# Start-up, output path and tail of the conditioned FFN kernel: finer first loads and splits, per-chunk output semaphores, chunked last store

A Trainium2 kernel in raw Bass, reviewed for correctness before it was run.

## The reference

~~~python
import numpy as np
import jax
import jax.numpy as jnp
def _softmax(x, axis=-1):
    return jax.nn.softmax(x, axis=axis)
def _gelu(x):
    return jax.nn.gelu(x, approximate=True)
def _silu(x):
    return jax.nn.silu(x)
def _sigmoid(x):
    return jax.nn.sigmoid(x)
def _layernorm(x, axis=-1, eps=1e-05):
    m = jnp.mean(x, axis=axis, keepdims=True)
    v = jnp.var(x, axis=axis, keepdims=True)
    return (x - m) / jnp.sqrt(v + eps)
def _scatter_add(tgt, idx, src, axis=0):
    return tgt.at[idx].add(src)
def _segment_sum(src, seg, n):
    return jax.ops.segment_sum(src, seg, n)
kernel_name = 'mk_adaln_ffn_d1_seqx_r4_26e5df'
def setup_inputs(seed: int=0):
    np.random.seed(seed)
    _w = jnp.asarray
    def _rec_inputs():
        import jax
        import jax.numpy as jnp
        _rk = jax.random.key(seed)
        x = -7.109e-05 + 0.9999 * jax.random.normal(jax.random.fold_in(_rk, 1), (128, 64, 1024), jnp.float32)
        _lenS = 64 - jax.random.randint(jax.random.fold_in(_rk, 7), (128,), 0, max(1, 64 // 4) + 1, jnp.int32)
        _lenS2 = 64 - jax.random.randint(jax.random.fold_in(_rk, 8), (128,), 0, max(1, 64 // 4) + 1, jnp.int32)
        itok_B_0_15 = jax.random.randint(jax.random.fold_in(_rk, 11), (128,), 0, 16, jnp.int32)
        return (x, itok_B_0_15)
    x, itok_B_0_15 = _rec_inputs()
    def _L0_cond_setup():
        import jax, jax.numpy as jnp
        import numpy as np
        B, C, T = (64, 64, 1024)
        S, D = (16, 64)
        key = jax.random.key(seed)
        k1, k2, k3 = jax.random.split(key, 3)
        x = jax.random.normal(k1, (B, C, T), dtype=jnp.float32)
        condition = jax.random.randint(k2, (B,), 0, S, dtype=jnp.int64)
        bound = float(np.sqrt(6.0 / C))
        weights = jax.random.uniform(k3, (S, C, D), dtype=jnp.float32, minval=-bound, maxval=bound)
        return {'x': x, 'condition': condition, 'weights': weights}
    _L0_cond_all = _L0_cond_setup()
    _L0_cond_in = {k: v for k, v in _L0_cond_all.items() if k in ('weights',)}
    del _L0_cond_all
    def _L0_ffn_setup():
        import jax, jax.numpy as jnp
        import numpy as np
        BATCH, TOK, DIM, OUT = (4, 512, 1024, 1024)
        E, R, TOP_K = (8, 16, 2)
        SCALING = 16.0 / R
        key = jax.random.key(seed)
        ks = jax.random.split(key, 6)
        return {'x': jax.random.normal(ks[0], (BATCH, TOK, DIM), dtype=jnp.float32), 'W_base': jax.random.normal(ks[1], (OUT, DIM), dtype=jnp.float32) / np.sqrt(DIM), 'b_base': jax.random.normal(ks[2], (OUT,), dtype=jnp.float32) * 0.01, 'W_gate': jax.random.normal(ks[3], (E, DIM), dtype=jnp.float32) * 0.01, 'A': jax.random.normal(ks[4], (E, R, DIM), dtype=jnp.float32) / np.sqrt(DIM), 'B': jax.random.normal(ks[5], (OUT, OUT // OUT * R * 0 + R), dtype=jnp.float32)[None].repeat(E, 0) * 0.0 + jax.random.normal(ks[5], (E, OUT, R), dtype=jnp.float32) * 0.02}
    _L0_ffn_all = _L0_ffn_setup()
    _L0_ffn_in = {k: v for k, v in _L0_ffn_all.items() if k in ('W_base', 'b_base', 'W_gate', 'A', 'B')}
    del _L0_ffn_all
    return {'x': x, 'itok_B_0_15': itok_B_0_15, 'L0_cond_weights': _L0_cond_in['weights'], 'L0_ffn_W_base': _L0_ffn_in['W_base'], 'L0_ffn_b_base': _L0_ffn_in['b_base'], 'L0_ffn_W_gate': _L0_ffn_in['W_gate'], 'L0_ffn_A': _L0_ffn_in['A'], 'L0_ffn_B': _L0_ffn_in['B']}
def reference(x, itok_B_0_15, L0_cond_weights, L0_ffn_W_base, L0_ffn_b_base, L0_ffn_W_gate, L0_ffn_A, L0_ffn_B):
    import jax
    import jax.numpy as jnp
    def _L0_cond_ref(x, condition, weights):
        import jax, jax.numpy as jnp
        import numpy as np
        B, C, T = (64, 64, 1024)
        S, D = (16, 64)
        W = weights[condition]
        return jnp.einsum('bct,bcd->bdt', x, W)
    def _L0_ffn_ref(x, W_base, b_base, W_gate, A, B):
        import jax, jax.numpy as jnp
        import numpy as np
        BATCH, TOK, DIM, OUT = (4, 512, 1024, 1024)
        E, R, TOP_K = (8, 16, 2)
        SCALING = 16.0 / R
        result = jnp.einsum('bnd,od->bno', x, W_base) + b_base
        logits = jnp.einsum('bnd,ed->bne', x, W_gate)
        probs = jax.nn.softmax(logits.astype(jnp.float32), axis=-1)
        top_p, top_i = jax.lax.top_k(probs, TOP_K)
        top_p = top_p / jnp.sum(top_p, axis=-1, keepdims=True)
        top_p = top_p.astype(x.dtype)
        route_w = jnp.sum(jax.nn.one_hot(top_i, E, dtype=x.dtype) * top_p[..., None], axis=-2)
        h = jnp.einsum('bnd,erd->bner', x, A)
        hw = h * route_w[..., None]
        delta = jnp.einsum('bner,eor->bno', hw, B)
        return result + delta * SCALING
    x = x + _L0_ffn_ref(_L0_cond_ref(x, itok_B_0_15, L0_cond_weights), L0_ffn_W_base, L0_ffn_b_base, L0_ffn_W_gate, L0_ffn_A, L0_ffn_B)
    return x
_drawn_inputs = setup_inputs
def setup_inputs(seed=0):
    import zlib
    import numpy as np
    out = dict(_drawn_inputs(seed))
    spreads = {}
    factors = {'L0_ffn_b_base': 8.0}
    for name, (base, spread) in spreads.items():
        noise = np.random.default_rng([zlib.crc32(name.encode()), seed]).standard_normal(out[name].shape)
        drawn = base * np.exp(spread * noise) if base else spread * noise
        out[name] = jnp.asarray(drawn.astype(out[name].dtype))
    for name, factor in factors.items():
        out[name] = (out[name] * factor).astype(out[name].dtype)
    return out
~~~

## The kernel before

This version passed the check below.

~~~python
from contextlib import ExitStack
import concourse.bass as bass
from concourse import mybir
F32 = mybir.dt.float32
F32R = mybir.dt.float32r
I32 = mybir.dt.int32
U32 = mybir.dt.uint32
ALU = mybir.AluOpType
ACT = mybir.ActivationFunctionType
P = 128
BANK = 512
BASE_COLS = [256, 384, 384]
PIECE = 2
def adaln_ffn(nc, x, x_t, cond, cond_w, w_t, b_t, b_base, out):
    ROWS, T = x.shape
    C, S, D = cond_w.shape
    ER, O = b_t.shape
    COLS = w_t.shape[1]
    HG = COLS - O
    E = HG - ER
    R = ER // E
    TILES = ROWS // P
    KT = T // P
    PAIRS = TILES // 2
    CHUNKS = len(BASE_COLS)
    PIECES = KT // PIECE
    width = [n + HG * (c == 0) for c, n in enumerate(BASE_COLS)]
    at = [sum(width[:c]) for c in range(CHUNKS)]
    base_at = [sum(BASE_COLS[:c]) for c in range(CHUNKS)]
    H_AT = BASE_COLS[0]
    L_AT = H_AT + ER
    assert C == D == P // 2 and ER == P and E == 8 and sum(BASE_COLS) == O and max(width) <= BANK
    with ExitStack() as ctx:
        def sb(name, shape, dt=F32):
            return ctx.enter_context(nc.sbuf_tensor(name, shape, dt))
        def psum(name):
            return ctx.enter_context(nc.psum_tensor(name, [P, BANK], F32))
        def sem(name):
            return ctx.enter_context(nc.semaphore(name))
        cond_sb = sb("cond_sb", [1, cond.shape[1]], I32)
        table_raw = sb("table_raw", [P, S, D])
        table = sb("table", [P, S, 2, D], F32R)
        w_raw = sb("w_raw", [P, KT, COLS])
        w_hi = sb("w_hi", [P, KT, COLS], F32R)
        w_lo = sb("w_lo", [P, KT, COLS], F32R)
        b_raw = sb("b_raw", [P, O])
        b_hi = sb("b_hi", [P, O], F32R)
        b_lo = sb("b_lo", [P, O], F32R)
        bias = sb("bias", [P, O])
        ident = sb("ident", [P, P])
        expert = sb("expert", [P, E])
        xt_sb = [sb(f"xt_sb{s}", [P, KT, P]) for s in range(2)]
        x_hi = [sb(f"x_hi{s}", [P, KT, P], F32R) for s in range(2)]
        x_lo = [sb(f"x_lo{s}", [P, KT, P], F32R) for s in range(2)]
        mix = [sb(f"mix{s}", [P, 2, P], F32R) for s in range(2)]
        o_sb = [sb(f"o_sb{s}", [P, O]) for s in range(2)]
        z_hi = sb("z_hi", [P, COLS], F32R)
        z_lo = sb("z_lo", [P, COLS], F32R)
        h_sb = sb("h_sb", [P, ER])
        top = sb("top", [P, 8])
        top_at = sb("top_at", [P, 8], U32)
        top_atf = sb("top_atf", [P, 2])
        neg_top = sb("neg_top", [P, 1])
        e2 = sb("e2", [P, 2])
        e_sum = sb("e_sum", [P, 1])
        e_inv = sb("e_inv", [P, 1])
        w2 = sb("w2", [P, 2])
        pick = sb("pick", [P, 2, E])
        route = sb("route", [P, E])
        hw = sb("hw", [P, ER])
        hwt_hi = sb("hwt_hi", [P, P], F32R)
        hwt_lo = sb("hwt_lo", [P, P], F32R)
        ps_z = [psum(f"ps_z{c}") for c in range(CHUNKS)]
        ps_out = [psum(f"ps_out{c}") for c in range(CHUNKS)]
        ps_hwt = psum("ps_hwt")
        s_cond_in = sem("cond_in")
        s_table_in = sem("table_in")
        s_b_in = sem("b_in")
        s_bias_in = sem("bias_in")
        s_w_in = [[sem(f"w_in{c}_{j}") for j in range(PIECES)] for c in range(CHUNKS)]
        s_mix_clear = sem("mix_clear")
        s_ident = sem("ident_made")
        s_iota = sem("iota_made")
        s_table_hi = sem("table_hi_made")
        s_table_lo = sem("table_lo_made")
        s_w_hi = sem("w_hi_made")
        s_w_lo = sem("w_lo_made")
        s_b_hi = sem("b_hi_made")
        s_b_lo = sem("b_lo_made")
        s_xt_in = [sem(f"xt_in{s}") for s in range(2)]
        s_x_in = [sem(f"x_in{s}") for s in range(2)]
        s_stored = [sem(f"stored{s}") for s in range(2)]
        s_x_hi = sem("x_hi_ready")
        s_x_lo = sem("x_lo_ready")
        s_mix = sem("mix_ready")
        s_z = sem("z_summed")
        s_z_hi = sem("z_hi_ready")
        s_z_lo = sem("z_lo_ready")
        s_mixed0 = sem("chunk0_mixed")
        s_h = sem("h_copied")
        s_top = sem("top_ready")
        s_top_at = sem("top_at_ready")
        s_top_atf = sem("top_atf_ready")
        s_neg_top = sem("neg_top_ready")
        s_e = sem("exp_ready")
        s_e_inv = sem("e_inv_ready")
        s_w2 = sem("w2_ready")
        s_pick = sem("pick_ready")
        s_route = sem("route_ready")
        s_hw = sem("hw_ready")
        s_hwt = sem("hwt_ready")
        s_hwt_hi = sem("hwt_hi_ready")
        s_hwt_lo = sem("hwt_lo_ready")
        s_out_mm = sem("out_summed")
        s_res = sem("residual_ready")
        s_out = sem("out_ready")
        def tiles(engine, step):
            for slot in range(2):
                step(0, slot)
            with engine.Fori(1, PAIRS - 1) as g:
                for slot in range(2):
                    step(g, slot)
            for slot in range(2):
                step(PAIRS - 1, slot)
        def first_pair(g):
            return isinstance(g, int) and g == 0
        def first(g, slot):
            return first_pair(g) and slot == 0
        def last(g, slot):
            return isinstance(g, int) and g == PAIRS - 1 and slot == 1
        def last_pair(g):
            return isinstance(g, int) and g == PAIRS - 1
        def cols(c):
            return slice(at[c], at[c] + width[c])
        block = ctx.enter_context(nc.Block())
        @block.sync
        def _(sp):
            w_src = w_t.rearrange("(k p) n -> p k n", p=P)
            def load_w(c, j):
                ks = slice(j * PIECE, (j + 1) * PIECE)
                sp.dma_start(w_raw[:, ks, cols(c)], w_src[:, ks, cols(c)]).then_inc(s_w_in[c][j], 16)
            sp.dma_start(xt_sb[0][:], x_t[0]).then_inc(s_xt_in[0], 16)
            for c in range(CHUNKS):
                for j in range(PIECES):
                    load_w(c, j)
                if c == 0:
                    sp.dma_start(xt_sb[1][:], x_t[1]).then_inc(s_xt_in[1], 16)
            sp.dma_start(o_sb[0][:], x[0:P, :]).then_inc(s_x_in[0], 16)
            sp.dma_start(o_sb[1][:], x[P:2 * P, :]).then_inc(s_x_in[1], 16)
            def load_xt(i, slot):
                sp.wait_ge(s_x_lo, i - 1)
                sp.dma_start(xt_sb[slot][:], x_t[bass.ds(i, 1)].rearrange("a p k r -> (a p) k r"))\
                    .then_inc(s_xt_in[slot], 16)
            def load_x(i, slot, stores):
                sp.wait_ge(s_stored[slot], stores * 16)
                sp.dma_start(o_sb[slot][:], x[bass.ds(i * P, P), :]).then_inc(s_x_in[slot], 16)
            def store(i, slot):
                sp.wait_ge(s_out, i * CHUNKS + CHUNKS)
                sp.dma_start(out[bass.ds(i * P, P), :], o_sb[slot][:]).then_inc(s_stored[slot], 16)
            load_xt(2, 0)
            load_xt(3, 1)
            store(0, 0)
            load_x(2, 0, 1)
            with sp.Fori(1, PAIRS - 1) as g:
                load_xt(g * 2 + 2, 0)
                store(g * 2 - 1, 1)
                load_x(g * 2 + 1, 1, g)
                load_xt(g * 2 + 3, 1)
                store(g * 2, 0)
                load_x(g * 2 + 2, 0, g + 1)
            store(TILES - 3, 1)
            load_x(TILES - 1, 1, PAIRS - 1)
            store(TILES - 2, 0)
            store(TILES - 1, 1)
            for slot in range(2):
                sp.wait_ge(s_stored[slot], 16 * PAIRS)
        @block.gpsimd
        def _(pool):
            for slot in range(2):
                pool.memset(mix[slot][:].bitcast(F32), 0.0).then_inc(s_mix_clear, 1)
            pool.memset(ident[:], 0.0).then_inc(s_mix_clear, 1)
            pool.iota(expert[:], [[1, E]], base=0, channel_multiplier=0,
                      allow_small_or_imprecise_dtypes=True).then_inc(s_iota, 1)
            pool.wait_ge(s_mix_clear, 3)
            pool.affine_select(out=ident[:], in_=ident[:], compare_op=ALU.not_equal, fill=1.0, base=0,
                               pattern=[[-1, P]], channel_multiplier=1).then_inc(s_ident, 1)
            def split_x(i, slot):
                pool.wait_ge(s_x_hi, i + 1)
                pool.tensor_tensor(x_lo[slot][:], xt_sb[slot][:], x_hi[slot][:].bitcast(F32),
                                   ALU.subtract).then_inc(s_x_lo, 1)
            pool.wait_ge(s_ident, 1)
            split_x(0, 0)
            pool.wait_ge(s_cond_in, 16)
            def step(g, slot):
                i = g * 2 + slot
                c = [pool.value_load(cond_sb[0:1, bass.ds(i * 2 + b, 1)], min_val=0, max_val=S - 1)
                     for b in range(2)]
                if first(g, slot):
                    pool.wait_ge(s_x_lo, 1)
                    pool.wait_ge(s_table_lo, 1)
                else:
                    pool.wait_ge(s_res, i)
                if not first_pair(g):
                    pool.wait_ge(s_out_mm, i - 1)
                for b in range(2):
                    part = slice(b * C, (b + 1) * C)
                    if b == 1:
                        pool.wait_ge(s_mix, 2 * i + 1)
                    pool.tensor_copy(mix[slot][part, :, b * D:(b + 1) * D],
                                     table[part, bass.ds(c[b], 1), :, :].rearrange("p a h d -> p (a h) d"))\
                        .then_inc(s_mix, 1)
                pool.wait_ge(s_mix, 2 * i + 2)
                if not last(g, slot):
                    split_x(i + 1, 1 - slot)
                if first(g, slot):
                    pool.wait_ge(s_bias_in, 16)
                pool.wait_ge(s_x_in[slot], (g + 1) * 16)
                pool.tensor_tensor(o_sb[slot][:], o_sb[slot][:], bias[:], ALU.add).then_inc(s_res, 1)
            tiles(pool, step)
        @block.scalar
        def _(act):
            act.dma_start(cond_sb[:], cond).then_inc(s_cond_in, 16)
            for b in range(2):
                act.dma_start(table_raw[b * C:(b + 1) * C], cond_w).then_inc(s_table_in, 16)
            act.dma_start(b_raw[:], b_t).then_inc(s_b_in, 16)
            act.dma_start(bias[:], b_base.to_broadcast([P, O])).then_inc(s_bias_in, 16)
            def w_top(c):
                for j in range(PIECES):
                    ks = slice(j * PIECE, (j + 1) * PIECE)
                    act.wait_ge(s_w_in[c][j], 16)
                    act.copy(w_hi[:, ks, cols(c)], w_raw[:, ks, cols(c)]).then_inc(s_w_hi, 1)
            def x_top(i, slot, loads, fresh=False):
                act.wait_ge(s_xt_in[slot], loads * 16)
                if not fresh:
                    act.wait_ge(s_z, i * CHUNKS - CHUNKS)
                act.copy(x_hi[slot][:], xt_sb[slot][:]).then_inc(s_x_hi, 1)
            def z_top(g, slot, c):
                i = g * 2 + slot
                if not first(g, slot):
                    act.wait_ge(s_mixed0 if c == 0 else s_out_mm, i)
                act.wait_ge(s_z, i * CHUNKS + c + 1)
                act.copy(z_hi[:, cols(c)], ps_z[c][:, 0:width[c]]).then_inc(s_z_hi, 1)
            def hwt_top(i):
                act.wait_ge(s_hwt, i + 1)
                act.copy(hwt_hi[:], ps_hwt[:, 0:P]).then_inc(s_hwt_hi, 1)
            x_top(0, 0, 1, fresh=True)
            w_top(0)
            act.wait_ge(s_table_in, 32)
            act.copy(table[:, :, 0, :], table_raw[:]).then_inc(s_table_hi, 1)
            def step(g, slot):
                i = g * 2 + slot
                if not first(g, slot):
                    hwt_top(i - 1)
                else:
                    w_top(1)
                z_top(g, slot, 0)
                if not last(g, slot):
                    x_top(i + 1, 1 - slot, g + slot + 1, fresh=first(g, slot))
                if first(g, slot):
                    w_top(2)
                    act.wait_ge(s_b_in, 16)
                    act.copy(b_hi[:], b_raw[:]).then_inc(s_b_hi, 1)
                z_top(g, slot, 1)
                act.wait_ge(s_neg_top, i + 1)
                act.activation(e2[:], top[:, 0:2], ACT.Exp, bias=neg_top[:], accum_out=e_sum[:]).then_inc(s_e, 1)
                z_top(g, slot, 2)
            tiles(act, step)
            hwt_top(TILES - 1)
        @block.vector
        def _(dve):
            def w_rest(c):
                for j in range(PIECES):
                    ks = slice(j * PIECE, (j + 1) * PIECE)
                    dve.wait_ge(s_w_hi, c * PIECES + j + 1)
                    dve.tensor_tensor(w_lo[:, ks, cols(c)], w_raw[:, ks, cols(c)],
                                      w_hi[:, ks, cols(c)].bitcast(F32), ALU.subtract).then_inc(s_w_lo, 1)
            def z_rest(i, c):
                dve.wait_ge(s_z_hi, i * CHUNKS + c + 1)
                dve.tensor_tensor(z_lo[:, cols(c)], ps_z[c][:, 0:width[c]], z_hi[:, cols(c)].bitcast(F32),
                                  ALU.subtract).then_inc(s_z_lo, 1)
            def hwt_rest(i):
                dve.wait_ge(s_hwt_hi, i + 1)
                dve.tensor_tensor(hwt_lo[:], ps_hwt[:, 0:P], hwt_hi[:].bitcast(F32),
                                  ALU.subtract).then_inc(s_hwt_lo, 1)
            def output(i, slot):
                dve.wait_ge(s_res, i + 1)
                dve.wait_ge(s_out_mm, i + 1)
                for c in range(CHUNKS):
                    part = slice(base_at[c], base_at[c] + BASE_COLS[c])
                    dve.tensor_tensor(o_sb[slot][:, part], ps_out[c][:, 0:BASE_COLS[c]], o_sb[slot][:, part],
                                      ALU.add).then_inc(s_out, 1)
            def gate(i):
                h, logits = ps_out[0][:, H_AT:L_AT], ps_out[0][:, L_AT:L_AT + E]
                dve.tensor_copy(h_sb[:], h).then_inc(s_h, 1)
                dve.max(top[:], logits).then_inc(s_top, 1)
                dve.wait_ge(s_top, i + 1)
                dve.tensor_scalar(neg_top[:], top[:, 0:1], -1.0, None, ALU.mult).then_inc(s_neg_top, 1)
                dve.max_index(top_at[:], top[:], logits).then_inc(s_top_at, 1)
                dve.wait_ge(s_top_at, i + 1)
                dve.tensor_copy(top_atf[:], top_at[:, 0:2]).then_inc(s_top_atf, 1)
                dve.wait_ge(s_e, i + 1)
                dve.reciprocal(e_inv[:], e_sum[:]).then_inc(s_e_inv, 1)
                dve.wait_ge(s_e_inv, i + 1)
                dve.tensor_scalar(w2[:], e2[:], e_inv[:], None, ALU.mult).then_inc(s_w2, 1)
                dve.wait_ge(s_top_atf, i + 1)
                dve.wait_ge(s_w2, i + 1)
                for j in range(2):
                    dve.tensor_scalar(pick[:, j, :], expert[:], top_atf[:, j:j + 1], w2[:, j:j + 1],
                                      ALU.is_equal, ALU.mult).then_inc(s_pick, 1)
                dve.wait_ge(s_pick, 2 * i + 2)
                dve.tensor_tensor(route[:], pick[:, 0, :], pick[:, 1, :], ALU.add).then_inc(s_route, 1)
                dve.wait_ge(s_h, i + 1)
                dve.wait_ge(s_route, i + 1)
                dve.tensor_tensor(hw[:].rearrange("p (e r) -> p e r", e=E), h_sb[:].rearrange("p (e r) -> p e r", e=E),
                                  route[:].unsqueeze(2).to_broadcast([P, E, R]), ALU.mult).then_inc(s_hw, 1)
            w_rest(0)
            dve.wait_ge(s_table_hi, 1)
            dve.tensor_tensor(table[:, :, 1, :], table_raw[:], table[:, :, 0, :].bitcast(F32),
                              ALU.subtract).then_inc(s_table_lo, 1)
            def step(g, slot):
                i = g * 2 + slot
                if first(g, slot):
                    w_rest(1)
                else:
                    hwt_rest(i - 1)
                z_rest(i, 0)
                if first(g, slot):
                    w_rest(2)
                    dve.wait_ge(s_b_hi, 1)
                    dve.tensor_tensor(b_lo[:], b_raw[:], b_hi[:].bitcast(F32), ALU.subtract).then_inc(s_b_lo, 1)
                    dve.wait_ge(s_iota, 1)
                else:
                    output(i - 1, 1 - slot)
                z_rest(i, 1)
                dve.wait_ge(s_mixed0, i + 1)
                gate(i)
                z_rest(i, 2)
            tiles(dve, step)
            hwt_rest(TILES - 1)
            output(TILES - 1, 1)
        @block.tensor
        def _(pe):
            def dense(g, slot, c, ks):
                i = g * 2 + slot
                for k in ks:
                    if k == 0 and c == 0:
                        pe.wait_ge(s_x_lo, i + 1)
                    if k == 0 and not first(g, slot):
                        pe.wait_ge(s_z_lo, (i - 1) * CHUNKS + c + 1)
                    if first(g, slot) and k % PIECE == 0:
                        pe.wait_ge(s_w_lo, c * PIECES + k // PIECE + 1)
                    for q, (a, w) in enumerate(((x_hi, w_hi), (x_hi, w_lo), (x_lo, w_hi))):
                        mm = pe.matmul(ps_z[c][:, 0:width[c]], a[slot][:, k, :], w[:, k, cols(c)],
                                       start=(k == 0 and q == 0), stop=(k == KT - 1 and q == 2))
                if k == KT - 1:
                    mm.then_inc(s_z, 1)
            def mix_chunk(i, slot, c, fresh):
                pe.wait_ge(s_z_lo, i * CHUNKS + c + 1)
                if c == 0:
                    pe.wait_ge(s_mix, 2 * i + 2)
                if not fresh:
                    pe.wait_ge(s_out, (i - 1) * CHUNKS + c + 1)
                for q, (m, z) in enumerate(((0, z_hi), (0, z_lo), (1, z_hi))):
                    mm = pe.matmul(ps_out[c][:, 0:width[c]], mix[slot][:, m, :], z[:, cols(c)],
                                   start=(q == 0), stop=(q == 2))
                if c == 0:
                    mm.then_inc(s_mixed0, 1)
            def turn_hw(i, fresh):
                if fresh:
                    pe.wait_ge(s_ident, 1)
                else:
                    pe.wait_ge(s_hwt_lo, i)
                pe.wait_ge(s_hw, i + 1)
                pe.transpose(ps_hwt[:, 0:P], hw[:], ident[:]).then_inc(s_hwt, 1)
            def lora(i, fresh):
                if fresh:
                    pe.wait_ge(s_b_lo, 1)
                pe.wait_ge(s_hwt_lo, i + 1)
                for c in range(CHUNKS):
                    part = slice(base_at[c], base_at[c] + BASE_COLS[c])
                    for q, (h, b) in enumerate(((hwt_hi, b_hi), (hwt_hi, b_lo), (hwt_lo, b_hi))):
                        mm = pe.matmul(ps_out[c][:, 0:BASE_COLS[c]], h[:], b[:, part], start=False,
                                       stop=(q == 2), skip_group_check=True)
                mm.then_inc(s_out_mm, 1)
            def finish(i, slot, fresh):
                for c in range(1, CHUNKS):
                    mix_chunk(i, slot, c, fresh)
                lora(i, fresh)
            def step(g, slot):
                i = g * 2 + slot
                second = first_pair(g) and slot == 1
                dense(g, slot, 0, range(KT // 2))
                if not first(g, slot):
                    turn_hw(i - 1, second)
                dense(g, slot, 0, range(KT // 2, KT))
                if not first(g, slot):
                    finish(i - 1, 1 - slot, second)
                dense(g, slot, 1, range(KT))
                mix_chunk(i, slot, 0, first(g, slot))
                dense(g, slot, 2, range(KT))
            tiles(pe, step)
            turn_hw(TILES - 1, False)
            finish(TILES - 1, 1, False)
def kernel(x, itok_B_0_15, L0_cond_weights, L0_ffn_W_base, L0_ffn_b_base, L0_ffn_W_gate, L0_ffn_A, L0_ffn_B):
    import numpy as np
    import concourse.bacc as bacc
    from concourse.bass_utils import run_bass_kernel_spmd
    batches, channels, t = x.shape
    experts, rank, _ = L0_ffn_A.shape
    o = L0_ffn_W_base.shape[0]
    rows = np.reshape(x, (batches * channels, t))
    n0 = BASE_COLS[0]
    w_rows = [L0_ffn_W_base[:n0], np.reshape(L0_ffn_A, (experts * rank, t)), L0_ffn_W_gate, L0_ffn_W_base[n0:]]
    arrays = {
        "x": rows,
        "x_t": np.transpose(np.reshape(rows, (-1, P, t // P, P)), (0, 3, 2, 1)),
        "cond": np.reshape(itok_B_0_15, (1, batches)),
        "cond_w": np.transpose(L0_cond_weights, (1, 0, 2)),
        "w_t": np.transpose(np.concatenate(w_rows)),
        "b_t": np.reshape(np.transpose(L0_ffn_B, (0, 2, 1)), (experts * rank, o)),
        "b_base": np.reshape(L0_ffn_b_base, (1, o)),
    }
    nc = bacc.Bacc("TRN2", target_bir_lowering=False, num_devices=1)
    ins, args = {}, []
    for name, a in arrays.items():
        a = np.ascontiguousarray(a)
        ins[f"in_{name}"] = a
        args.append(nc.dram_tensor(f"in_{name}", a.shape, mybir.dt.from_np(a.dtype), kind="ExternalInput").ap())
    out = nc.dram_tensor("out_x", (batches * channels, o), F32, kind="ExternalOutput").ap()
    adaln_ffn(nc, *args, out)
    r = run_bass_kernel_spmd(nc, [ins], core_ids=[0])
    return np.reshape(r.results[0]["out_x"], (batches, channels, o))
~~~

## The change

The change shortens the ends of the pipeline. Tile 0 is loaded and split in two halves, with VectorE computing its low part, and the first weight chunk arrives in eight pieces so that TensorE starts sooner. The constant loads move to the sync queue in order of need, and a small Exp runs early on ScalarE. The LoRA step now signals `s_out_mm` once per chunk, so output adds start earlier, and the last tile is stored chunk by chunk.

~~~diff
--- before.py
+++ after.py
@@ -9,9 +9,9 @@
 ACT = mybir.ActivationFunctionType
 P = 128
 BANK = 512
 BASE_COLS = [256, 384, 384]
-PIECE = 2
+PIECE = [1, 2, 2]
 def adaln_ffn(nc, x, x_t, cond, cond_w, w_t, b_t, b_base, out):
     ROWS, T = x.shape
     C, S, D = cond_w.shape
     ER, O = b_t.shape
@@ -22,9 +22,11 @@
     TILES = ROWS // P
     KT = T // P
     PAIRS = TILES // 2
     CHUNKS = len(BASE_COLS)
-    PIECES = KT // PIECE
+    KH = KT // 2
+    PIECES = [KT // n for n in PIECE]
+    pieces_before = [sum(PIECES[:c]) for c in range(CHUNKS)]
     width = [n + HG * (c == 0) for c, n in enumerate(BASE_COLS)]
     at = [sum(width[:c]) for c in range(CHUNKS)]
     base_at = [sum(BASE_COLS[:c]) for c in range(CHUNKS)]
     H_AT = BASE_COLS[0]
@@ -60,8 +62,9 @@
         top = sb("top", [P, 8])
         top_at = sb("top_at", [P, 8], U32)
         top_atf = sb("top_atf", [P, 2])
         neg_top = sb("neg_top", [P, 1])
+        one = sb("one", [P, 2])
         e2 = sb("e2", [P, 2])
         e_sum = sb("e_sum", [P, 1])
         e_inv = sb("e_inv", [P, 1])
         w2 = sb("w2", [P, 2])
@@ -76,9 +79,14 @@
         s_cond_in = sem("cond_in")
         s_table_in = sem("table_in")
         s_b_in = sem("b_in")
         s_bias_in = sem("bias_in")
-        s_w_in = [[sem(f"w_in{c}_{j}") for j in range(PIECES)] for c in range(CHUNKS)]
+        s_w_in = [[sem(f"w_in{c}_{j}") for j in range(PIECES[c])] for c in range(CHUNKS)]
+        s_xt0_in = [sem(f"xt0_in{h}") for h in range(2)]
+        s_x0_hi = sem("x0_hi_made")
+        s_x0_lo = sem("x0_lo_made")
+        s_one = sem("one_made")
+        s_warm = sem("exp_warm")
         s_mix_clear = sem("mix_clear")
         s_ident = sem("ident_made")
         s_iota = sem("iota_made")
         s_table_hi = sem("table_hi_made")
@@ -89,8 +97,9 @@
         s_b_lo = sem("b_lo_made")
         s_xt_in = [sem(f"xt_in{s}") for s in range(2)]
         s_x_in = [sem(f"x_in{s}") for s in range(2)]
         s_stored = [sem(f"stored{s}") for s in range(2)]
+        s_stored_last = sem("stored_last")
         s_x_hi = sem("x_hi_ready")
         s_x_lo = sem("x_lo_ready")
         s_mix = sem("mix_ready")
         s_z = sem("z_summed")
@@ -129,36 +138,49 @@
         def last(g, slot):
             return isinstance(g, int) and g == PAIRS - 1 and slot == 1
         def last_pair(g):
             return isinstance(g, int) and g == PAIRS - 1
+        def piece(c, j):
+            return slice(j * PIECE[c], (j + 1) * PIECE[c])
+        def half(h):
+            return slice(h * KH, (h + 1) * KH)
         def cols(c):
             return slice(at[c], at[c] + width[c])
         block = ctx.enter_context(nc.Block())
         @block.sync
         def _(sp):
             w_src = w_t.rearrange("(k p) n -> p k n", p=P)
             def load_w(c, j):
-                ks = slice(j * PIECE, (j + 1) * PIECE)
+                ks = piece(c, j)
                 sp.dma_start(w_raw[:, ks, cols(c)], w_src[:, ks, cols(c)]).then_inc(s_w_in[c][j], 16)
-            sp.dma_start(xt_sb[0][:], x_t[0]).then_inc(s_xt_in[0], 16)
-            for c in range(CHUNKS):
-                for j in range(PIECES):
-                    load_w(c, j)
-                if c == 0:
-                    sp.dma_start(xt_sb[1][:], x_t[1]).then_inc(s_xt_in[1], 16)
+            for h in range(2):
+                sp.dma_start(xt_sb[0][:, half(h), :], x_t[0][:, half(h), :]).then_inc(s_xt0_in[h], 16)
+                load_w(0, h)
+            for j in range(2, PIECES[0]):
+                load_w(0, j)
+            for b in range(2):
+                sp.dma_start(table_raw[b * C:(b + 1) * C], cond_w).then_inc(s_table_in, 16)
+            for j in range(PIECES[1]):
+                load_w(1, j)
+            sp.dma_start(xt_sb[1][:], x_t[1]).then_inc(s_xt_in[1], 16)
+            for j in range(PIECES[2]):
+                load_w(2, j)
+            sp.dma_start(b_raw[:], b_t).then_inc(s_b_in, 16)
+            sp.dma_start(bias[:], b_base.to_broadcast([P, O])).then_inc(s_bias_in, 16)
             sp.dma_start(o_sb[0][:], x[0:P, :]).then_inc(s_x_in[0], 16)
             sp.dma_start(o_sb[1][:], x[P:2 * P, :]).then_inc(s_x_in[1], 16)
             def load_xt(i, slot):
-                sp.wait_ge(s_x_lo, i - 1)
+                sp.wait_ge(s_x_lo, i - 2)
                 sp.dma_start(xt_sb[slot][:], x_t[bass.ds(i, 1)].rearrange("a p k r -> (a p) k r"))\
                     .then_inc(s_xt_in[slot], 16)
             def load_x(i, slot, stores):
                 sp.wait_ge(s_stored[slot], stores * 16)
                 sp.dma_start(o_sb[slot][:], x[bass.ds(i * P, P), :]).then_inc(s_x_in[slot], 16)
             def store(i, slot):
                 sp.wait_ge(s_out, i * CHUNKS + CHUNKS)
                 sp.dma_start(out[bass.ds(i * P, P), :], o_sb[slot][:]).then_inc(s_stored[slot], 16)
-            load_xt(2, 0)
+            sp.wait_ge(s_x0_lo, 2)
+            sp.dma_start(xt_sb[0][:], x_t[2]).then_inc(s_xt_in[0], 16)
             load_xt(3, 1)
             store(0, 0)
             load_x(2, 0, 1)
             with sp.Fori(1, PAIRS - 1) as g:
@@ -170,11 +192,15 @@
                 load_x(g * 2 + 2, 0, g + 1)
             store(TILES - 3, 1)
             load_x(TILES - 1, 1, PAIRS - 1)
             store(TILES - 2, 0)
-            store(TILES - 1, 1)
-            for slot in range(2):
-                sp.wait_ge(s_stored[slot], 16 * PAIRS)
+            for c in range(CHUNKS):
+                part = slice(base_at[c], base_at[c] + BASE_COLS[c])
+                sp.wait_ge(s_out, (TILES - 1) * CHUNKS + c + 1)
+                sp.dma_start(out[(TILES - 1) * P:, part], o_sb[1][:, part]).then_inc(s_stored_last, 16)
+            sp.wait_ge(s_stored[0], 16 * PAIRS)
+            sp.wait_ge(s_stored[1], 16 * (PAIRS - 1))
+            sp.wait_ge(s_stored_last, 16 * CHUNKS)
         @block.gpsimd
         def _(pool):
             for slot in range(2):
                 pool.memset(mix[slot][:].bitcast(F32), 0.0).then_inc(s_mix_clear, 1)
@@ -184,25 +210,23 @@
             pool.wait_ge(s_mix_clear, 3)
             pool.affine_select(out=ident[:], in_=ident[:], compare_op=ALU.not_equal, fill=1.0, base=0,
                                pattern=[[-1, P]], channel_multiplier=1).then_inc(s_ident, 1)
             def split_x(i, slot):
-                pool.wait_ge(s_x_hi, i + 1)
+                pool.wait_ge(s_x_hi, i)
                 pool.tensor_tensor(x_lo[slot][:], xt_sb[slot][:], x_hi[slot][:].bitcast(F32),
                                    ALU.subtract).then_inc(s_x_lo, 1)
-            pool.wait_ge(s_ident, 1)
-            split_x(0, 0)
             pool.wait_ge(s_cond_in, 16)
             def step(g, slot):
                 i = g * 2 + slot
                 c = [pool.value_load(cond_sb[0:1, bass.ds(i * 2 + b, 1)], min_val=0, max_val=S - 1)
                      for b in range(2)]
                 if first(g, slot):
-                    pool.wait_ge(s_x_lo, 1)
+                    pool.wait_ge(s_ident, 1)
                     pool.wait_ge(s_table_lo, 1)
                 else:
                     pool.wait_ge(s_res, i)
                 if not first_pair(g):
-                    pool.wait_ge(s_out_mm, i - 1)
+                    pool.wait_ge(s_out_mm, (i - 1) * CHUNKS)
                 for b in range(2):
                     part = slice(b * C, (b + 1) * C)
                     if b == 1:
                         pool.wait_ge(s_mix, 2 * i + 1)
@@ -219,15 +243,13 @@
             tiles(pool, step)
         @block.scalar
         def _(act):
             act.dma_start(cond_sb[:], cond).then_inc(s_cond_in, 16)
-            for b in range(2):
-                act.dma_start(table_raw[b * C:(b + 1) * C], cond_w).then_inc(s_table_in, 16)
-            act.dma_start(b_raw[:], b_t).then_inc(s_b_in, 16)
-            act.dma_start(bias[:], b_base.to_broadcast([P, O])).then_inc(s_bias_in, 16)
-            def w_top(c):
-                for j in range(PIECES):
-                    ks = slice(j * PIECE, (j + 1) * PIECE)
+            act.wait_ge(s_one, 1)
+            act.activation(e2[:], one[:], ACT.Exp).then_inc(s_warm, 1)
+            def w_top(c, js):
+                for j in js:
+                    ks = piece(c, j)
                     act.wait_ge(s_w_in[c][j], 16)
                     act.copy(w_hi[:, ks, cols(c)], w_raw[:, ks, cols(c)]).then_inc(s_w_hi, 1)
             def x_top(i, slot, loads, fresh=False):
                 act.wait_ge(s_xt_in[slot], loads * 16)
@@ -236,29 +258,35 @@
                 act.copy(x_hi[slot][:], xt_sb[slot][:]).then_inc(s_x_hi, 1)
             def z_top(g, slot, c):
                 i = g * 2 + slot
                 if not first(g, slot):
-                    act.wait_ge(s_mixed0 if c == 0 else s_out_mm, i)
+                    if c == 0:
+                        act.wait_ge(s_mixed0, i)
+                    else:
+                        act.wait_ge(s_out_mm, (i - 1) * CHUNKS + c + 1)
                 act.wait_ge(s_z, i * CHUNKS + c + 1)
                 act.copy(z_hi[:, cols(c)], ps_z[c][:, 0:width[c]]).then_inc(s_z_hi, 1)
             def hwt_top(i):
                 act.wait_ge(s_hwt, i + 1)
                 act.copy(hwt_hi[:], ps_hwt[:, 0:P]).then_inc(s_hwt_hi, 1)
-            x_top(0, 0, 1, fresh=True)
-            w_top(0)
+            for h in range(2):
+                act.wait_ge(s_xt0_in[h], 16)
+                act.copy(x_hi[0][:, half(h), :], xt_sb[0][:, half(h), :]).then_inc(s_x0_hi, 1)
+                w_top(0, [h])
+            w_top(0, range(2, PIECES[0]))
             act.wait_ge(s_table_in, 32)
             act.copy(table[:, :, 0, :], table_raw[:]).then_inc(s_table_hi, 1)
             def step(g, slot):
                 i = g * 2 + slot
                 if not first(g, slot):
                     hwt_top(i - 1)
                 else:
-                    w_top(1)
+                    w_top(1, range(PIECES[1]))
                 z_top(g, slot, 0)
                 if not last(g, slot):
-                    x_top(i + 1, 1 - slot, g + slot + 1, fresh=first(g, slot))
+                    x_top(i + 1, 1 - slot, g + slot + (slot == 0), fresh=first(g, slot))
                 if first(g, slot):
-                    w_top(2)
+                    w_top(2, range(PIECES[2]))
                     act.wait_ge(s_b_in, 16)
                     act.copy(b_hi[:], b_raw[:]).then_inc(s_b_hi, 1)
                 z_top(g, slot, 1)
                 act.wait_ge(s_neg_top, i + 1)
@@ -267,12 +295,13 @@
             tiles(act, step)
             hwt_top(TILES - 1)
         @block.vector
         def _(dve):
-            def w_rest(c):
-                for j in range(PIECES):
-                    ks = slice(j * PIECE, (j + 1) * PIECE)
-                    dve.wait_ge(s_w_hi, c * PIECES + j + 1)
+            dve.memset(one[:], 1.0).then_inc(s_one, 1)
+            def w_rest(c, js):
+                for j in js:
+                    ks = piece(c, j)
+                    dve.wait_ge(s_w_hi, pieces_before[c] + j + 1)
                     dve.tensor_tensor(w_lo[:, ks, cols(c)], w_raw[:, ks, cols(c)],
                                       w_hi[:, ks, cols(c)].bitcast(F32), ALU.subtract).then_inc(s_w_lo, 1)
             def z_rest(i, c):
                 dve.wait_ge(s_z_hi, i * CHUNKS + c + 1)
@@ -283,10 +312,10 @@
                 dve.tensor_tensor(hwt_lo[:], ps_hwt[:, 0:P], hwt_hi[:].bitcast(F32),
                                   ALU.subtract).then_inc(s_hwt_lo, 1)
             def output(i, slot):
                 dve.wait_ge(s_res, i + 1)
-                dve.wait_ge(s_out_mm, i + 1)
                 for c in range(CHUNKS):
+                    dve.wait_ge(s_out_mm, i * CHUNKS + c + 1)
                     part = slice(base_at[c], base_at[c] + BASE_COLS[c])
                     dve.tensor_tensor(o_sb[slot][:, part], ps_out[c][:, 0:BASE_COLS[c]], o_sb[slot][:, part],
                                       ALU.add).then_inc(s_out, 1)
             def gate(i):
@@ -312,21 +341,26 @@
                 dve.wait_ge(s_h, i + 1)
                 dve.wait_ge(s_route, i + 1)
                 dve.tensor_tensor(hw[:].rearrange("p (e r) -> p e r", e=E), h_sb[:].rearrange("p (e r) -> p e r", e=E),
                                   route[:].unsqueeze(2).to_broadcast([P, E, R]), ALU.mult).then_inc(s_hw, 1)
-            w_rest(0)
+            for h in range(2):
+                dve.wait_ge(s_x0_hi, h + 1)
+                dve.tensor_tensor(x_lo[0][:, half(h), :], xt_sb[0][:, half(h), :],
+                                  x_hi[0][:, half(h), :].bitcast(F32), ALU.subtract).then_inc(s_x0_lo, 1)
+                w_rest(0, [h])
+            w_rest(0, range(2, PIECES[0]))
             dve.wait_ge(s_table_hi, 1)
             dve.tensor_tensor(table[:, :, 1, :], table_raw[:], table[:, :, 0, :].bitcast(F32),
                               ALU.subtract).then_inc(s_table_lo, 1)
             def step(g, slot):
                 i = g * 2 + slot
                 if first(g, slot):
-                    w_rest(1)
+                    w_rest(1, range(PIECES[1]))
                 else:
                     hwt_rest(i - 1)
                 z_rest(i, 0)
                 if first(g, slot):
-                    w_rest(2)
+                    w_rest(2, range(PIECES[2]))
                     dve.wait_ge(s_b_hi, 1)
                     dve.tensor_tensor(b_lo[:], b_raw[:], b_hi[:].bitcast(F32), ALU.subtract).then_inc(s_b_lo, 1)
                     dve.wait_ge(s_iota, 1)
                 else:
@@ -342,14 +376,16 @@
         def _(pe):
             def dense(g, slot, c, ks):
                 i = g * 2 + slot
                 for k in ks:
-                    if k == 0 and c == 0:
-                        pe.wait_ge(s_x_lo, i + 1)
+                    if k % KH == 0 and c == 0 and first(g, slot):
+                        pe.wait_ge(s_x0_lo, k // KH + 1)
+                    elif k == 0 and c == 0:
+                        pe.wait_ge(s_x_lo, i)
                     if k == 0 and not first(g, slot):
                         pe.wait_ge(s_z_lo, (i - 1) * CHUNKS + c + 1)
-                    if first(g, slot) and k % PIECE == 0:
-                        pe.wait_ge(s_w_lo, c * PIECES + k // PIECE + 1)
+                    if first(g, slot) and k % PIECE[c] == 0:
+                        pe.wait_ge(s_w_lo, pieces_before[c] + k // PIECE[c] + 1)
                     for q, (a, w) in enumerate(((x_hi, w_hi), (x_hi, w_lo), (x_lo, w_hi))):
                         mm = pe.matmul(ps_z[c][:, 0:width[c]], a[slot][:, k, :], w[:, k, cols(c)],
                                        start=(k == 0 and q == 0), stop=(k == KT - 1 and q == 2))
                 if k == KT - 1:
@@ -371,22 +407,24 @@
                 else:
                     pe.wait_ge(s_hwt_lo, i)
                 pe.wait_ge(s_hw, i + 1)
                 pe.transpose(ps_hwt[:, 0:P], hw[:], ident[:]).then_inc(s_hwt, 1)
-            def lora(i, fresh):
-                if fresh:
-                    pe.wait_ge(s_b_lo, 1)
-                pe.wait_ge(s_hwt_lo, i + 1)
-                for c in range(CHUNKS):
-                    part = slice(base_at[c], base_at[c] + BASE_COLS[c])
-                    for q, (h, b) in enumerate(((hwt_hi, b_hi), (hwt_hi, b_lo), (hwt_lo, b_hi))):
-                        mm = pe.matmul(ps_out[c][:, 0:BASE_COLS[c]], h[:], b[:, part], start=False,
-                                       stop=(q == 2), skip_group_check=True)
+            def lora(i, c, fresh):
+                if c == 0:
+                    if fresh:
+                        pe.wait_ge(s_b_lo, 1)
+                    pe.wait_ge(s_hwt_lo, i + 1)
+                part = slice(base_at[c], base_at[c] + BASE_COLS[c])
+                for q, (h, b) in enumerate(((hwt_hi, b_hi), (hwt_hi, b_lo), (hwt_lo, b_hi))):
+                    mm = pe.matmul(ps_out[c][:, 0:BASE_COLS[c]], h[:], b[:, part], start=False,
+                                   stop=(q == 2), skip_group_check=True)
                 mm.then_inc(s_out_mm, 1)
             def finish(i, slot, fresh):
-                for c in range(1, CHUNKS):
-                    mix_chunk(i, slot, c, fresh)
-                lora(i, fresh)
+                mix_chunk(i, slot, 1, fresh)
+                lora(i, 0, fresh)
+                lora(i, 1, fresh)
+                mix_chunk(i, slot, 2, fresh)
+                lora(i, 2, fresh)
             def step(g, slot):
                 i = g * 2 + slot
                 second = first_pair(g) and slot == 1
                 dense(g, slot, 0, range(KT // 2))
~~~

## The check

The check is the build for the chip, then a run in the instruction-level simulator with its race detector on. The run must end, and the outputs must be finite and agree with the reference within bounds. The ways it can end:

A. it passes
B. a data race: two accesses to the same memory (SBUF, PSUM or DRAM) that nothing orders, a PSUM bank conflict among them
C. a semaphore race: a wait that different increments can meet, or an increment or clear that is not ordered with a wait and can change what the wait sees
D. deadlock or hang: instructions wait on each other for ever, whether the build finds the cycle, the simulator stops, or the run times out
E. NaN or inf turns up in an output or on the way
F. wrong values: finite, but they differ from the reference by more than the check allows
G. a read of memory that was never written or still holds another tile's data, or an access out of bounds
H. the build refuses the kernel: no space, an operand or instruction that the hardware rules do not allow, or a check of the builder such as low-precision accumulation
I. the chip stops the program with an error

## The review, before the run

Sizes: TILES=64, KT=8, KH=4, PAIRS=32, CHUNKS=3, PIECES=[8,4,4], `pieces_before`=[0,8,12].

**s_out_mm, now three increments a tile.** After `lora(i, c)` the count is 3i+c+1.
- `output` waits `i * CHUNKS + c + 1`, which is exact for its bank.
- `z_top` for c>0 waits `(i - 1) * CHUNKS + c + 1`. `mix_chunk(i-1, c)`, the last reader of `z_hi[:, cols(c)]`, precedes `lora(i-1, c)` on the in-order TensorE. DVE's rewrite of `z_lo` follows through `s_z_hi`.
- Pool's `mix[slot]` rewrite waits `(i - 1) * CHUNKS`, the end of tile i-2. No old per-tile count remains.

**PSUM.** Each `ps_*` tensor is a full 2 KiB bank, seven in all. DVE can now read `ps_out[0]` while TensorE writes `ps_out[1]` or `ps_out[2]`, which are other banks. `mix_chunk` still waits `s_out >= (i-1)*3+c+1` before restarting a bank. `lora(i,0)` accumulates into bank 0 only after `s_hwt_lo`, so after the gate's reads. Accumulation flags are unchanged.

**s_x_hi / s_x_lo, shifted by one.** Tile 0 uses `s_x0_hi` and `s_x0_lo`, so both counters equal t after tile t.
- `split_x(t)` waits t, and `dense` waits `s_x_lo >= i`.
- `load_xt(t)` waits t-2, the tile that last held the slot.
- Tile 2's load waits `s_x0_lo >= 2`. That covers both DVE reads and, through `s_x0_hi`, both ACT reads.
- `x_top(2)` overwrites `x_hi[0]` after `s_z >= 3`. `dense(0,0)` waited for both halves, at k=0 and k=4.

**s_xt_in.** Slot 0 now gets 31 loads (tiles 2 to 62) and slot 1 gets 32. `g + slot + (slot == 0)` is g+1 for either slot. Tile 2 waits 16, tile 62 waits 31·16 and tile 63 waits 32·16. The bool added to a loop expression is unusual, but bool is an int in Python.

**Weights.** ACT and DVE both process chunk 0 in the order 0, 1, 2..7, then chunks 1 and 2. `s_w_hi` and `s_w_lo` reach 8, 12 and 16. TensorE waits `pieces_before[c] + k // PIECE[c] + 1`, which is k+1 for chunk 0. Each load piece has its own semaphore.

**Tail.** `s_stored[0]` gets 32 stores. `s_stored[1]` gets 31 (tiles 1 to 61), matching `16 * (PAIRS - 1)`. `s_stored_last` gets 48. Each partial store reads columns of `o_sb[1]` that DVE has finished; later adds touch disjoint columns.

**Deadlock.** SP issues all start-up loads with no wait. ACT waits `s_one`, which DVE sets first. The ACT/DVE exchange over halves and pieces has the same order on both sides. `finish` needs `z_rest(i-1,2)`, `hwt_rest(i-1)` and `output(i-2)`, all issued on DVE before it waits on that `finish`. The steady-state waits are otherwise equal to or weaker than the old ones.

**Least trusted: the warm-up.** `act.activation(e2[:], one[:], ACT.Exp).then_inc(s_warm, 1)` writes `e2`, and nothing waits on `s_warm`. The next writer of `e2` is ACT's real Exp after `s_neg_top`. The chain is a later ACT `x_hi` copy → `s_x0_hi` → DVE → `s_x0_lo` → TensorE → `s_mixed0` → DVE gate → `s_neg_top`. ACT is a strict FIFO (the Trainium skill, "TensorE: Matmul & The Clock Gate"), so that copy's completion implies the warm-up's. The earlier version already relied on ordered ACT completions in its `s_w_hi` counts. The input is 1.0 and is ordered by `s_one`, so no NaN arises.

**Pool.** The removed `split_x(0)` left its `s_ident` wait, which moved into the first step. The `mix` clears are still waited on through `s_mix_clear`.

**Space and build.** The new SBUF tensor holds 8 bytes a partition; SBUF stays at roughly 190 KB. About 70 semaphores are used. `x_lo[0]` is written as F32R by DVE, as `w_lo` already is. Moving constants to SP stays on hardware DGE.

**Numerics.** The same products and the same three-term split; the added Exp result is overwritten.

Chances: A 89, B 4, C 2, D 1, E 0.5, F 1, G 0.5, H 1.5, I 0.5.
Forecast: A

## The result

The version passed the check.

## Which parts matter

Each of these was run through the same check:

- the change without its part at lines 160 to 199 (from `load_xt(2, 0)`) of the kernel before: failed with a data race ("RaceCondition: Single-core race (core 0) / WRITE(xt_sb0) without proper synchronization with prior op READ(xt_sb0) which is DVE instruction #2, but this WRITE is only synchronized with DVE instructions through #0. The current op is SDMA packets on HWDGE queue of SP (qSPDynamicHW) engines 0,1,2,3,4,5,6,7,8,9,10,11,12,13,14,15 (#25 on engine 0). / Prior Instruction I-672 : DVE TensorTensor wait:S[x0_hi_made]>=1 out=[dt.float32r@x_lo0_set:[[1024, 128], [1, 512]]] in=[dt.float32@xt_sb0_set:[[1024, 128], [1, 512]], dt.float32@x_hi0_set:[[1024, 128], [1, 512]]")

## Why

The evidence is one pass and one failing run with a part left out. The line count puts that part from `load_xt(2, 0)` to the first-trip `pool.wait_ge(s_x_lo, 1)`. It therefore also holds the chunked last store, the `split_x` wait and the removal of `split_x(0, 0)`.

**Tile 2's load into `xt_sb[0]`: decided by the run.** Tile 0's low part is now made by VectorE and counted in `s_x0_lo`, not `s_x_lo`. The new `load_xt` waits `i - 2`, which is 0 for tile 2, so it would hold nothing. The change issues this load apart, after `sp.wait_ge(s_x0_lo, 2)`.

Count 2 means both VectorE subtractions have read their half of `xt_sb[0]`. Each waited `s_x0_hi >= h + 1`, so both ScalarE copies have read it too.

With the old `load_xt(2, 0)` left in, the detector reports `WRITE(xt_sb0)` against a prior `READ(xt_sb0)` by a VectorE TensorTensor with `wait:S[x0_hi_made]>=1`. That is the first half's subtraction (h = 0). Lowering the wait to `sp.wait_ge(s_x0_lo, 1)` would leave the second half's read unordered (not run).

**The counters shifted by one.** `s_x_hi` and `s_x_lo` now reach t after tile t. `pool.wait_ge(s_x_hi, i)`, `pe.wait_ge(s_x_lo, i)` and `sp.wait_ge(s_x_lo, i - 2)` all follow that shift. A leftover `i + 1` in `split_x` would ask for the next tile's high part. On ScalarE the next tile's `x_top` comes after this tile's `z_top` of chunk 0, which waits on `s_z` for TensorE's chunk 0 of this tile, and TensorE starts that chunk only after this `split_x`. That would be a cycle (not run).

**`s_out_mm`, three increments a tile.** `lora(i, c)` brings it to 3i + c + 1. `output` waits that number. For chunks 1 and 2 `z_top` waits `(i - 1) * CHUNKS + c + 1`; `mix_chunk(i-1, c)` precedes that `lora` on TensorE. Pool's mix rewrite waits `(i - 1) * CHUNKS`, the end of tile i - 2. An old wait of `i` in `z_top` would at i = 3 be met by tile 0 alone and would no longer stand for tile 2's mix; the order would then rest on the `s_z` wait that follows, since TensorE issues `dense` of chunks 1 and 2 after `finish(i-1)` (not run).

**PSUM.** VectorE may now add from `ps_out[0]` while TensorE works in `ps_out[1]` or `ps_out[2]`. Each tensor fills its own bank, and `mix_chunk` still waits on that chunk's `s_out` before restarting it.

**Tail.** Slot 0 has 32 whole stores. Slot 1 has 31, plus three chunk stores on `s_stored_last`. The waits `16 * PAIRS`, `16 * (PAIRS - 1)` and `16 * CHUNKS` match. Keeping `16 * PAIRS` for slot 1 would leave SP waiting for a store that never comes (not run).

**Warm-up Exp.** It writes `e2`, and nothing waits on `s_warm`. Its input is ordered by `s_one`. The real Exp on the same engine overwrites `e2` after `s_neg_top`, and VectorE reads `e2` only behind `s_e`.

**What is not settled.** The failing run reports one race, so it says nothing separate about the tail, the `split_x` wait or the moved `s_ident` wait. The `s_out_mm` counts, the warm-up and the weight pieces were tested only by the pass as a whole. No timing is shown.

## On a chip

The pass leaves open whether the start-up and tail are faster on a chip, and how far the chip's `ACT.Exp` and float32r products differ from the simulated ones; no chip run is shown. The Trainium skill's page on ScalarE says the exp table is built to a budget of 400 ULP.

## The review in hindsight

The forecast of A was right. The deciding step was the counting of the shifted counters, above all "Tile 2's load waits `s_x0_lo >= 2`. That covers both DVE reads and, through `s_x0_hi`, both ACT reads." The run with that part left out fails on this buffer, against the first of those VectorE reads.

One flaw is of emphasis. The review gave its least trust to the warm-up Exp. The run with the part left out shows a hazard at tile 2's load, where the usual helper's wait had become 0. The review listed `load_xt(t)` as waiting t-2 and the special load as waiting 2, but did not say that the helper would have given tile 2 no protection at all.

## What to carry to other kernels

When the first trip's work moves to another engine and another semaphore, recompute every wait on the old counter, and look for waits that have dropped to 0. Check that the first reuse of each of that trip's buffers is ordered after all the pieces of that work; here tile 2's load waits on the new semaphore for its full count, and the run without that wait was a data race on `xt_sb0`. When several DMAs that can be in flight together share one semaphore, wait for the total of all their increments, since the Trainium skill's "DMA: Bandwidth & Descriptors" says a partial count does not tell which bytes have landed.
